# Software pipelining of the attention pass: placement of the second half of the probability-value product, its PSUM evacuation, and the split of the token-projection matmuls

A Trainium2 kernel in raw Bass, reviewed for correctness before it was run.

## The reference

~~~python
import numpy as np
import jax
import jax.numpy as jnp
def _softmax(x, axis=-1):
    return jax.nn.softmax(x, axis=axis)
def _gelu(x):
    return jax.nn.gelu(x, approximate=True)
def _silu(x):
    return jax.nn.silu(x)
def _sigmoid(x):
    return jax.nn.sigmoid(x)
def _layernorm(x, axis=-1, eps=1e-05):
    m = jnp.mean(x, axis=axis, keepdims=True)
    v = jnp.var(x, axis=axis, keepdims=True)
    return (x - m) / jnp.sqrt(v + eps)
def _scatter_add(tgt, idx, src, axis=0):
    return tgt.at[idx].add(src)
def _segment_sum(src, seg, n):
    return jax.ops.segment_sum(src, seg, n)
kernel_name = 'mk_vit_tower_cls_d1_tok_img1024_r4_d450f7'
def setup_inputs(seed: int=0):
    np.random.seed(seed)
    _w = jnp.asarray
    def _rec_inputs():
        import jax
        import jax.numpy as jnp
        _rk = jax.random.key(seed)
        x = -0.00016672 + 0.999947 * jax.random.normal(jax.random.fold_in(_rk, 1), (128, 3, 224, 224), jnp.float32)
        cls_tok = 0.02 * jax.random.normal(jax.random.fold_in(_rk, 5), (1, 1, 256), jnp.float32)
        return (x, cls_tok)
    x, cls_tok = _rec_inputs()
    def _L0_tok_setup():
        import jax, jax.numpy as jnp
        import numpy as np
        PATCH = 16
        key = jax.random.key(seed)
        k1, k2, k3 = jax.random.split(key, 3)
        B, C, H, Wd = (64, 3, 96, 96)
        patch_dim = C * PATCH * PATCH
        embed_dim = 256
        x = jax.random.normal(k1, (B, C, H, Wd), dtype=jnp.float32)
        W = jax.random.normal(k2, (embed_dim, patch_dim), dtype=jnp.float32) * patch_dim ** (-0.5)
        b = jax.random.normal(k3, (embed_dim,), dtype=jnp.float32) * 0.01
        return {'x': x, 'W': W, 'b': b}
    _L0_tok_all = _L0_tok_setup()
    _L0_tok_in = {k: v for k, v in _L0_tok_all.items() if k in ('W', 'b')}
    del _L0_tok_all
    def _L0_attn_setup():
        import jax, jax.numpy as jnp
        import numpy as np
        B, T, D = (2, 512, 256)
        H = 16
        HD = D // H
        DL = 128
        NR = 64
        EPS = 1.1920929e-07
        def _rms_norm(x, w):
            ms = jnp.mean(jnp.square(x), axis=-1, keepdims=True)
            return x * jax.lax.rsqrt(ms + EPS) * w
        key = jax.random.key(seed)
        ks = jax.random.split(key, 10)
        s = 0.02
        return {'x': jax.random.normal(ks[0], (B, T, D), dtype=jnp.float32), 'W_DQ': jax.random.normal(ks[1], (DL, HD), dtype=jnp.float32) * s, 'W_UQ': jax.random.normal(ks[2], (HD, DL), dtype=jnp.float32) * s, 'W_DKV': jax.random.normal(ks[3], (2 * DL, HD), dtype=jnp.float32) * s, 'W_UKV': jax.random.normal(ks[4], (2 * HD, 2 * DL), dtype=jnp.float32) * s, 'W_QR': jax.random.normal(ks[5], (NR, HD), dtype=jnp.float32) * s, 'W_KR': jax.random.normal(ks[6], (NR, HD), dtype=jnp.float32) * s, 'W_O': jax.random.normal(ks[7], (HD, HD), dtype=jnp.float32) * s, 'q_norm_w': jnp.ones((HD,), dtype=jnp.float32), 'k_norm_w': jnp.ones((HD,), dtype=jnp.float32)}
    _L0_attn_all = _L0_attn_setup()
    _L0_attn_in = {k: v for k, v in _L0_attn_all.items() if k in ('W_DQ', 'W_UQ', 'W_DKV', 'W_UKV', 'W_QR', 'W_KR', 'W_O', 'q_norm_w', 'k_norm_w')}
    del _L0_attn_all
    def _L0_ffn_setup():
        import jax, jax.numpy as jnp
        import numpy as np
        B, S, DIM = (4, 1024, 256)
        BASE_COUPLING = 0.1
        NUM_CYCLES = 3
        def _gelu(x):
            return jax.nn.gelu(x, approximate=False)
        def _coupling_net(h, w1, b1, w2, b2, w3, b3, w4, b4):
            h = _gelu(h @ w1 + b1)
            h = _gelu(h @ w2 + b2)
            h = _gelu(h @ w3 + b3)
            return jax.nn.sigmoid(h @ w4 + b4)
        def _global_net(h, w1, b1, w2, b2, w3, b3):
            h = _gelu(h @ w1 + b1)
            h = _gelu(h @ w2 + b2)
            return jax.nn.sigmoid(h @ w3 + b3)
        def _twist(x):
            o_r, o_i, p_r, p_i = jnp.split(x, 4, axis=-1)
            return jnp.concatenate([p_r, -p_i, -o_r, o_i], axis=-1)
        key = jax.random.key(seed)
        ks = jax.random.split(key, 9)
        d = DIM
        def w(k, fan_in, fan_out):
            return jax.random.normal(k, (fan_in, fan_out), dtype=jnp.float32) / np.sqrt(fan_in).astype(np.float32)
        inp = {'x': jax.random.normal(ks[0], (B, S, d), dtype=jnp.float32)}
        cn_dims = [(d, d), (d, d // 2), (d // 2, d // 4), (d // 4, 1)]
        for i, (a, b) in enumerate(cn_dims):
            inp[f'cn_w{i + 1}'] = w(ks[1 + i], a, b)
            inp[f'cn_b{i + 1}'] = jnp.zeros((b,), dtype=jnp.float32)
        gc_dims = [(d, d // 2), (d // 2, d // 4), (d // 4, 1)]
        for i, (a, b) in enumerate(gc_dims):
            inp[f'gc_w{i + 1}'] = w(ks[5 + i], a, b)
            inp[f'gc_b{i + 1}'] = jnp.zeros((b,), dtype=jnp.float32)
        inp['adaptive_range'] = jnp.full((1,), 0.2, dtype=jnp.float32)
        return inp
    _L0_ffn_all = _L0_ffn_setup()
    _L0_ffn_in = {k: v for k, v in _L0_ffn_all.items() if k in ('cn_w1', 'cn_b1', 'cn_w2', 'cn_b2', 'cn_w3', 'cn_b3', 'cn_w4', 'cn_b4', 'gc_w1', 'gc_b1', 'gc_w2', 'gc_b2', 'gc_w3', 'gc_b3', 'adaptive_range')}
    del _L0_ffn_all
    return {'x': x, 'cls_tok': cls_tok, 'L0_tok_W': _L0_tok_in['W'], 'L0_tok_b': _L0_tok_in['b'], 'L0_attn_W_DQ': _L0_attn_in['W_DQ'], 'L0_attn_W_UQ': _L0_attn_in['W_UQ'], 'L0_attn_W_DKV': _L0_attn_in['W_DKV'], 'L0_attn_W_UKV': _L0_attn_in['W_UKV'], 'L0_attn_W_QR': _L0_attn_in['W_QR'], 'L0_attn_W_KR': _L0_attn_in['W_KR'], 'L0_attn_W_O': _L0_attn_in['W_O'], 'L0_attn_q_norm_w': _L0_attn_in['q_norm_w'], 'L0_attn_k_norm_w': _L0_attn_in['k_norm_w'], 'L0_ffn_cn_w1': _L0_ffn_in['cn_w1'], 'L0_ffn_cn_b1': _L0_ffn_in['cn_b1'], 'L0_ffn_cn_w2': _L0_ffn_in['cn_w2'], 'L0_ffn_cn_b2': _L0_ffn_in['cn_b2'], 'L0_ffn_cn_w3': _L0_ffn_in['cn_w3'], 'L0_ffn_cn_b3': _L0_ffn_in['cn_b3'], 'L0_ffn_cn_w4': _L0_ffn_in['cn_w4'], 'L0_ffn_cn_b4': _L0_ffn_in['cn_b4'], 'L0_ffn_gc_w1': _L0_ffn_in['gc_w1'], 'L0_ffn_gc_b1': _L0_ffn_in['gc_b1'], 'L0_ffn_gc_w2': _L0_ffn_in['gc_w2'], 'L0_ffn_gc_b2': _L0_ffn_in['gc_b2'], 'L0_ffn_gc_w3': _L0_ffn_in['gc_w3'], 'L0_ffn_gc_b3': _L0_ffn_in['gc_b3'], 'L0_ffn_adaptive_range': _L0_ffn_in['adaptive_range']}
def reference(x, cls_tok, L0_tok_W, L0_tok_b, L0_attn_W_DQ, L0_attn_W_UQ, L0_attn_W_DKV, L0_attn_W_UKV, L0_attn_W_QR, L0_attn_W_KR, L0_attn_W_O, L0_attn_q_norm_w, L0_attn_k_norm_w, L0_ffn_cn_w1, L0_ffn_cn_b1, L0_ffn_cn_w2, L0_ffn_cn_b2, L0_ffn_cn_w3, L0_ffn_cn_b3, L0_ffn_cn_w4, L0_ffn_cn_b4, L0_ffn_gc_w1, L0_ffn_gc_b1, L0_ffn_gc_w2, L0_ffn_gc_b2, L0_ffn_gc_w3, L0_ffn_gc_b3, L0_ffn_adaptive_range):
    import jax
    import jax.numpy as jnp
    def _L0_tok_ref(x, W, b):
        import jax, jax.numpy as jnp
        import numpy as np
        PATCH = 16
        B, C, H, Wd = x.shape
        ph = pw = PATCH
        gh, gw = (H // ph, Wd // pw)
        patches = x.reshape(B, C, gh, ph, gw, pw)
        patches = patches.transpose(0, 2, 4, 1, 3, 5).reshape(B, gh * gw, C * ph * pw)
        out = jnp.einsum('bnp,dp->bnd', patches, W) + b
        return out
    def _L0_attn_ref(x, W_DQ, W_UQ, W_DKV, W_UKV, W_QR, W_KR, W_O, q_norm_w, k_norm_w):
        import jax, jax.numpy as jnp
        import numpy as np
        B, T, D = (2, 512, 256)
        H = 16
        HD = D // H
        DL = 128
        NR = 64
        EPS = 1.1920929e-07
        def _rms_norm(x, w):
            ms = jnp.mean(jnp.square(x), axis=-1, keepdims=True)
            return x * jax.lax.rsqrt(ms + EPS) * w
        b, t, d = x.shape
        scale = HD ** (-0.5)
        xh = x.reshape(b, t, H, HD).transpose(0, 2, 1, 3)
        c_q = jnp.einsum('bhtd,ld->bhtl', xh, W_DQ)
        q_c = jnp.einsum('bhtl,dl->bhtd', c_q, W_UQ)
        q_c_norm = _rms_norm(q_c, q_norm_w)
        q_r = jnp.einsum('bhtd,rd->bhtr', q_c_norm, W_QR)
        q = jnp.concatenate([q_c_norm, q_r], axis=-1)
        c_kv = jnp.einsum('bhtd,ld->bhtl', xh, W_DKV)
        kv = jnp.einsum('bhtl,dl->bhtd', c_kv, W_UKV)
        k_c, v_c = (kv[..., :HD], kv[..., HD:])
        k_c_norm = _rms_norm(k_c, k_norm_w)
        k_r = jnp.einsum('bhtd,rd->bhtr', xh, W_KR)
        k = jnp.concatenate([k_c_norm, k_r], axis=-1)
        scores = jnp.einsum('bhqd,bhkd->bhqk', q, k) * scale
        causal = jnp.triu(jnp.full((t, t), -jnp.inf, dtype=scores.dtype), k=1)
        attn = jax.nn.softmax(scores + causal, axis=-1)
        ctx = jnp.einsum('bhqk,bhkd->bhqd', attn, v_c)
        out = jnp.einsum('bhtd,od->bhto', ctx, W_O)
        return out.transpose(0, 2, 1, 3).reshape(b, t, d)
    def _L0_ffn_ref(x, cn_w1, cn_b1, cn_w2, cn_b2, cn_w3, cn_b3, cn_w4, cn_b4, gc_w1, gc_b1, gc_w2, gc_b2, gc_w3, gc_b3, adaptive_range):
        import jax, jax.numpy as jnp
        import numpy as np
        B, S, DIM = (4, 1024, 256)
        BASE_COUPLING = 0.1
        NUM_CYCLES = 3
        def _gelu(x):
            return jax.nn.gelu(x, approximate=False)
        def _coupling_net(h, w1, b1, w2, b2, w3, b3, w4, b4):
            h = _gelu(h @ w1 + b1)
            h = _gelu(h @ w2 + b2)
            h = _gelu(h @ w3 + b3)
            return jax.nn.sigmoid(h @ w4 + b4)
        def _global_net(h, w1, b1, w2, b2, w3, b3):
            h = _gelu(h @ w1 + b1)
            h = _gelu(h @ w2 + b2)
            return jax.nn.sigmoid(h @ w3 + b3)
        def _twist(x):
            o_r, o_i, p_r, p_i = jnp.split(x, 4, axis=-1)
            return jnp.concatenate([p_r, -p_i, -o_r, o_i], axis=-1)
        global_context = x.mean(axis=1, keepdims=True)
        gf = _global_net(global_context, gc_w1, gc_b1, gc_w2, gc_b2, gc_w3, gc_b3)
        out = x
        for _ in range(NUM_CYCLES):
            tf = _coupling_net(out, cn_w1, cn_b1, cn_w2, cn_b2, cn_w3, cn_b3, cn_w4, cn_b4)
            combined = 0.7 * gf + 0.3 * tf
            coupling = BASE_COUPLING + adaptive_range * (combined - 0.5) * 2.0
            out = out + coupling * _twist(out)
        return out
    h = _L0_tok_ref(x, L0_tok_W, L0_tok_b)
    h = jnp.concatenate([jnp.broadcast_to(cls_tok, (h.shape[0], 1, h.shape[2])), h], axis=1)
    h = h + _L0_attn_ref(_layernorm(h, axis=-1), L0_attn_W_DQ, L0_attn_W_UQ, L0_attn_W_DKV, L0_attn_W_UKV, L0_attn_W_QR, L0_attn_W_KR, L0_attn_W_O, L0_attn_q_norm_w, L0_attn_k_norm_w)
    h = h + _L0_ffn_ref(_layernorm(h, axis=-1), L0_ffn_cn_w1, L0_ffn_cn_b1, L0_ffn_cn_w2, L0_ffn_cn_b2, L0_ffn_cn_w3, L0_ffn_cn_b3, L0_ffn_cn_w4, L0_ffn_cn_b4, L0_ffn_gc_w1, L0_ffn_gc_b1, L0_ffn_gc_w2, L0_ffn_gc_b2, L0_ffn_gc_w3, L0_ffn_gc_b3, L0_ffn_adaptive_range)
    return h
_drawn_inputs = setup_inputs
def setup_inputs(seed=0):
    import zlib
    import numpy as np
    out = dict(_drawn_inputs(seed))
    spreads = {'L0_attn_q_norm_w': (1.0, 0.6),
     'L0_attn_k_norm_w': (1.0, 0.6),
     'L0_ffn_cn_b1': (0.0, 2.0),
     'L0_ffn_cn_b2': (0.0, 2.0),
     'L0_ffn_cn_b3': (0.0, 2.0),
     'L0_ffn_gc_b1': (0.0, 0.8),
     'L0_ffn_gc_b2': (0.0, 0.8)}
    factors = {'L0_tok_b': 5.527,
     'L0_attn_W_DQ': 8.0,
     'L0_attn_W_UQ': 8.0,
     'L0_attn_W_DKV': 8.0,
     'L0_attn_W_UKV': 8.0,
     'L0_attn_W_QR': 8.0,
     'L0_attn_W_KR': 8.0,
     'L0_attn_W_O': 8.0,
     'L0_ffn_cn_w1': 7.329,
     'L0_ffn_cn_w2': 7.463,
     'L0_ffn_cn_w3': 5.973,
     'L0_ffn_cn_w4': 7.032,
     'L0_ffn_gc_w1': 8.0,
     'L0_ffn_gc_w2': 8.0,
     'L0_ffn_gc_w3': 5.735}
    for name, (base, spread) in spreads.items():
        noise = np.random.default_rng([zlib.crc32(name.encode()), seed]).standard_normal(out[name].shape)
        drawn = base * np.exp(spread * noise) if base else spread * noise
        out[name] = jnp.asarray(drawn.astype(out[name].dtype))
    for name, factor in factors.items():
        out[name] = (out[name] * factor).astype(out[name].dtype)
    return out
~~~

## The kernel before

This version passed the check below.

Parts that the change does not touch are left out, as marked.

~~~python
from contextlib import ExitStack
import concourse.bass as bass
from concourse import mybir
F32 = mybir.dt.float32
BF16 = mybir.dt.bfloat16
F32R = mybir.dt.float32r
ALU = mybir.AluOpType
ACT = mybir.ActivationFunctionType
AX = mybir.AxisListType
P = 128
D = 256
FT = D // P
H = 16
HD = D // H
SLOT = 32
HG = H // 4
LN_EPS = 1e-5
RMS_EPS = 1.1920929e-07
NEG = -1e30
CYCLES = 3
LN_EXP_SET = 6
Q, K, V, R = range(4)
# ... lines 23 to 26 left out
def build(nc, a, out):
    B, _, KT, NP = a["x"].shape
    T = NP + 1
    TS = [P, T - P]
    T1 = TS[1]
    TE = T + T % 2
    E1 = TE - P
    DL = a["wdq"].shape[0]
    NR = a["wqr"].shape[0]
# ... lines 36 to 38 left out
    h1_dram = nc.dram_tensor("h1_scratch", (B, T, D), F32, kind="Internal").ap()
    ctx = ExitStack()
    with ctx:
        def sb(name, shape, dt=F32):
            return ctx.enter_context(nc.sbuf_tensor(name, shape, dt))
        def sem(name):
            return ctx.enter_context(nc.semaphore(name))
        ps = ctx.enter_context(nc.psum_tensor("ps", [P, 8, 512], F32))
        w_tok = sb("w_tok", [P, KT, D])
        tok_add = sb("tok_add", [P, 2, D])
        w_qkv = sb("w_qkv", [P, 4, 8, HD])
# ... lines 50 to 87 left out
        c_base = sb("c_base", [P, 1])
        xb = sb("xb", [P, 2, KT, T])
        h = sb("h", [P, 2, 2, D])
        h1 = sb("h1", [P, 2, 2, D])
# ... lines 92 to 123 left out
        X = sb("X", [P, 2, 3, FT, N2])
# ... lines 125 to 136 left out
        SA, SB, TT, TK, W = 0, (1, 2), (3, 4), 5, (6, 7)
        QB = (TK, W[1], TT[0], TT[1])
        KB = (SB[0], SB[1], W[0], TK)
        TOK = (SA, W[0])
        WQ = ((W[0], W[1]), (W[1], W[0]))
# ... lines 142 to 158 left out
        qkv_done = sem("qkv_done")
        qkv_ready = sem("qkv_ready")
        sq_ready = sem("sq_ready")
        ss_ready = sem("ss_ready")
# ... lines 163 to 205 left out
        PAIRS = B // 4
# ... lines 207 to 240 left out
        N_CV = 15
        N_W = 16 * (len(small_w) + 1)
# ... lines 243 to 313 left out
        def _(pool):
# ... lines 315 to 326 left out
            g.affine_select(out=mask0[:], in_=mask0[:], compare_op=ALU.is_ge, fill=NEG, base=0,
                            pattern=[[0, 4], [-1, P]], channel_multiplier=1).then_inc(s_cp, 1)
            g.affine_select(out=mask1[:], in_=mask1[:], compare_op=ALU.is_ge, fill=NEG, base=0,
                            pattern=[[0, 2], [-1, E1]], channel_multiplier=1).then_inc(s_cp, 1)
            g.affine_select(out=sign[:], in_=sign[:], compare_op=ALU.is_ge, fill=-1.0, base=P // 2 - 1,
                            pattern=[[0, 1]], channel_multiplier=-1).then_inc(s_cp, 1)
            def wait(semaphore, value):
                pool.wait_ge(semaphore, value).then_inc(pool_waits, 1)
            def norm(m, t):
                M = TS[t]
                n = m * 2 + t + 1
                wait(mv_ready, n)
                g.tensor_scalar(ve[:M, t, :], mv[:M, t, 1:2], LN_EPS, None, ALU.add).then_inc(ve_done, 1)
                pool.wait_ge(ve_done, n)
                g.tensor_tensor(rstd[:M, t, :], ve[:M, t, :], power[:M, 0:1], ALU.pow).then_inc(rstd_done, 1)
            def select(m, i):
                wait(e_done, m * 12 + 3 * i + 2)
                v = p0[:, i, :, 0:P]
                g.affine_select(out=v, in_=v, compare_op=ALU.is_ge, fill=0.0, base=0,
                                pattern=[[0, HG], [1, P]], channel_multiplier=-1).then_inc(m_done, 1)
                wait(e_done, m * 12 + 3 * i + 3)
                v = p1[:T1, i, :, :]
                g.affine_select(out=v, in_=v, compare_op=ALU.is_ge, fill=0.0, base=0,
                                pattern=[[0, HG], [1, T1]], channel_multiplier=-1).then_inc(m_done, 1)
            def residual(m, par):
                for t in range(2):
                    M = TS[t]
                    pool.wait_ge(att_ready, m * 2 + t + 1)
                    if later(m, 2):
                        pool.wait_ge(h1_stored[par], m * 16 - 16 * par + 1)
                    g.tensor_tensor(h1[:M, par, t, :], h[:M, par, t, :], att[:M, t, :], ALU.add)\
                     .then_inc(h1_ready, 1)
            def step(n, par, new, old, late):
                if late:
                    residual(n - 2, par)
                if new:
                    norm(n, 0)
                    norm(n, 1)
                if old:
                    for i in range(4):
                        select(n - 1, i)
            pool.wait_ge(s_w, N_W)
            images(pool, step)
            def norm2(i, c):
                wait(mv2_ready[c], i * 4 + 4)
                g.tensor_scalar(ve2[:, c, :], mv2[:, c, :, 1], LN_EPS, None, ALU.add).then_inc(ve2_done[c], 1)
                pool.wait_ge(ve2_done[c], i + 1)
                g.tensor_tensor(rstd2[:, c, :], ve2[:, c, :], power[:, 0:4], ALU.pow).then_inc(rstd2_done[c], 1)
            with pool.Fori(0, PAIRS) as i:
                for c in range(2):
                    norm2(i, c)
        @block.scalar
        def _(act):
            s = nc.scalar
            def copy(o, i_):
                return s.activation(o, i_, ACT.Copy)
            def exps(m, i):
                for jj in range(2):
                    act.wait_ge(t_done, m * 12 + 3 * i + jj + 1)
                    s.activation(p0[:, i, 2 * jj:2 * jj + 2, :],
                                 ps[:, TT[jj], 0:2 * TE].rearrange("p (a b) -> p a b", b=TE)[:, :, 0:T],
                                 ACT.Exp).then_inc(e_done, 1)
                act.wait_ge(t_done, m * 12 + 3 * i + 3)
                s.activation(p1[:T1, i, :, :], ps[:T1, TK, 0:4 * E1].rearrange("p (a b) -> p a b", b=E1)[:, :, 0:T1],
                             ACT.Exp).then_inc(e_done, 1)
            def hnT_copy(m, t):
                act.wait_ge(hnT_done, m * 2 + t + 1)
                a, b = t * P, t * P + TS[t]
                copy(hnT[:, :, a:b], ps[:, W[1 - t], 0:N2].rearrange("p (f n) -> p f n", f=FT)[:, :, a:b])\
                    .then_inc(hnT_ready, 1)
            def qkv_copy(m, par, t, f):
                M = TS[t]
                bank = ps[:M, WQ[t][f], :].rearrange("p (s h d) -> p s h d", s=4, d=HD)
                act.wait_ge(qkv_done, m * 4 + 2 * t + f + 1)
                s.activation(sq[:M, t, :, 8 * f:8 * f + 8, :], bank[:, Q:K + 1], ACT.Square).then_inc(sq_ready, 1)
                copy(qkv[:M, par, t, :, 8 * f:8 * f + 8, 0:HD], bank).then_inc(qkv_ready, 1)
            def rms(m, t):
                M = TS[t]
                n = m * 2 + t + 1
                act.wait_ge(ss_ready, n)
                s.activation(ls[:M, t, :], ss[:M, t, :], ACT.Ln, bias=rms_eps[:M, 0:1], scale=1.0 / HD)\
                 .then_inc(ls_ready, 1)
                act.wait_ge(ls_ready, n)
                s.activation(rs[:M, t, :], ls[:M, t, :], ACT.Exp, scale=-0.5).then_inc(rs_ready, 1)
            def q_high_part(m, par, t):
                M = TS[t]
                act.wait_ge(qk_normed, m * 2 + t + 1)
                x_ = qkv[:M, par, t, Q, :, 0:HD].rearrange("p h (o d) -> p h o d", o=1)
                copy(q2[:M, t, :, 0:3:2, :], x_.to_broadcast([M, H, 2, HD])).then_inc(q_high, 1)
            def qT_copy(m):
                for b in range(4):
                    act.wait_ge(qk_transposed, m * 8 + b + 1)
                    copy(qT[:, 2 * b:2 * b + 2, :], ps[:, QB[b], 0:2 * TE].rearrange("p (a b) -> p a b", b=TE))\
                        .then_inc(qT_ready, 1)
            def ctx1(m):
                act.wait_ge(pv_done, m * 2 + 2)
                copy(ctxT[:, 2:4, :], ps[:, W[0], 0:N2].rearrange("p (a b) -> p a b", b=T))\
                    .then_inc(ctx1_ready, 1)
            def step(n, par, new, old, late):
                if old:
                    qT_copy(n - 1)
                if new:
                    hnT_copy(n, 0)
                    qkv_copy(n, par, 0, 0)
                    qkv_copy(n, par, 0, 1)
                if old:
                    exps(n - 1, 0)
                if new:
                    hnT_copy(n, 1)
                    rms(n, 0)
                if old:
                    exps(n - 1, 1)
                if new:
                    qkv_copy(n, par, 1, 0)
                if old:
                    exps(n - 1, 2)
                if new:
                    qkv_copy(n, par, 1, 1)
                    rms(n, 1)
                    q_high_part(n, par, 0)
                if old:
                    exps(n - 1, 3)
                if new:
                    q_high_part(n, par, 1)
                if old:
                    ctx1(n - 1)
            s.add_instruction(mybir.InstLoadActFuncSet(name=nc.get_next_instruction_name(), ins=[], outs=[],
                                                       engine=s.engine, act_func_set_id=LN_EXP_SET))
            act.wait_ge(s_cv, N_CV)
            act.wait_ge(s_cp, 10)
            images(act, step)
            def x_copy(i, c):
                for f in range(FT):
                    act.wait_ge(x_done[c], i * 2 + f + 1)
                    copy(X[:, c, 0, f, :], ps[:, 4 * c + f, 0:N2]).then_inc(x_ready[c], 1)
            def gnet(i, c, l):
                act.wait_ge(g_done[c], i * 3 + l + 1)
                if l == 0:
                    s.activation(ga1[:, c, :], ps[:G1, 4 * c + 3, 0:2], ACT.Gelu, bias=gc_b1[:, 0:1],
                                 scale=1.0 / T).then_inc(g_ready[c], 1)
                elif l == 1:
                    s.activation(ga2[:, c, :], ps[:G2, 4 * c + 3, 0:2], ACT.Gelu, bias=gc_b2[:, 0:1])\
                     .then_inc(g_ready[c], 1)
                else:
                    s.activation(gth[:, c, :], ps[:, 4 * c + 3, 0:2], ACT.Tanh, bias=gc_b3[:, 1:2], scale=0.5)\
                     .then_inc(g_ready[c], 1)
            def layer(i, c, cyc, l):
                n = (i * CYCLES + cyc) * 5
                if l == 0:
                    for mt in range(2):
                        act.wait_ge(l_done[c], n + mt + 1)
                        s.activation(a1[:, c, mt, :], ps[:, 4 * c + mt, 0:N2], ACT.Gelu,
                                     bias=cn_b1[:, mt:mt + 1]).then_inc(l_ready[c], 1)
                elif l == 1:
                    act.wait_ge(l_done[c], n + 3)
                    s.activation(a2[:, c, :], ps[:, 4 * c + 2, 0:N2], ACT.Gelu, bias=cn_b2[:, 0:1])\
                     .then_inc(l_ready[c], 1)
                elif l == 2:
                    act.wait_ge(l_done[c], n + 4)
                    s.activation(a3[:, c, :], ps[:F3, 4 * c + 3, 0:N2], ACT.Gelu, bias=cn_b3[:, 0:1])\
                     .then_inc(l_ready[c], 1)
                else:
                    act.wait_ge(l_done[c], n + 5)
                    s.activation(th[:, c, :], ps[:, 4 * c + 2, 0:N2], ACT.Tanh, bias=cn_b4[:, 1:2], scale=0.5)\
                     .then_inc(l_ready[c], 1)
            def pass2(i, prev, nxt):
                for cyc in range(CYCLES):
                    last = nxt and cyc == CYCLES - 1
                    layer(i, 0, cyc, 0)
                    if last:
                        gnet(i + 1, 0, 0)
                    if cyc == 0 and prev:
                        gnet(i, 1, 2)
                    if cyc or prev:
                        layer(i if cyc else i - 1, 1, (cyc - 1) % CYCLES, 2)
                    layer(i, 0, cyc, 1)
                    if cyc or prev:
                        layer(i if cyc else i - 1, 1, (cyc - 1) % CYCLES, 3)
                    layer(i, 0, cyc, 2)
                    layer(i, 0, cyc, 3)
                    if nxt and cyc == 1:
                        x_copy(i + 1, 0)
                    if last:
                        gnet(i + 1, 0, 1)
                    layer(i, 1, cyc, 0)
                    if last:
                        gnet(i + 1, 1, 0)
                    layer(i, 1, cyc, 1)
                    if nxt and cyc == 1:
                        x_copy(i + 1, 1)
                    if last:
                        gnet(i + 1, 0, 2)
                        gnet(i + 1, 1, 1)
            for c in range(2):
                x_copy(0, c)
            for l in range(3):
                for c in range(2):
                    gnet(0, c, l)
            pairs(act, pass2)
            layer(PAIRS - 1, 1, CYCLES - 1, 2)
            layer(PAIRS - 1, 1, CYCLES - 1, 3)
        @block.vector
        def _(dve):
            v = nc.vector
            v.memset(w_qkv[:], 0.0).then_inc(s_cv, 1)
            v.memset(qkv[:], 0.0).then_inc(s_cv, 1)
            v.memset(xb[:, :, :, 0:1], 0.0).then_inc(s_cv, 1)
            v.memset(mxT[:].bitcast(F32), 0.0).then_inc(s_cv, 1)
            v.memset(q2[:].bitcast(F32), 0.0).then_inc(s_cv, 1)
            v.memset(k2[:].bitcast(F32), 0.0).then_inc(s_cv, 1)
            dve.wait_ge(s_cv, 2)
            v.memset(qkv[:, :, :, V, :, HD:HD + 1].rearrange("p a t h o -> p (a t) h o"), 1.0).then_inc(s_cv, 1)
            dve.wait_ge(s_w, N_W)
            v.tensor_scalar(wq_row[:], wq_row[:], float(HD) ** -0.5, None, ALU.mult).then_inc(s_cv, 1)
            dve.wait_ge(s_cv, 8)
            v.tensor_tensor(wk_row[:], wk_row[:], wq_row[:], ALU.mult).then_inc(s_cv, 1)
            dve.wait_ge(s_cp, 10)
            v.memset(mv2[:], 1.0).then_inc(s_cv, 1)
            v.tensor_copy(ident_b[:], ident[:]).then_inc(s_cv, 1)
            v.tensor_copy(ident_r[:], ident[:]).then_inc(s_cv, 1)
            v.tensor_copy(cn_w4r[:], cn_w4[:, 0:1].to_broadcast([F3, P]))
            v.tensor_copy(gc_w3r[:], gc_w3[:, 0:1].to_broadcast([G2, P]))
            v.tensor_scalar(cn_b4[:, 1:2], cn_b4[:, 0:1], 0.5, None, ALU.mult)
            v.tensor_scalar(gc_b3[:, 1:2], gc_b3[:, 0:1], 0.5, None, ALU.mult)
            v.tensor_scalar(c_tf[:], sign[:], ar[:, 0:1], 0.3, ALU.mult, ALU.mult).then_inc(s_cv, 1)
# ... lines 552 to 560 left out
            def embed(m, par, t):
                M = TS[t]
# ... lines 563 to 567 left out
            def stats(m, par, t):
                M = TS[t]
# ... lines 570 to 574 left out
            def hn_apply(m, par, t):
                M = TS[t]
# ... lines 577 to 582 left out
            def rms_sum(m, t):
                M = TS[t]
# ... lines 585 to 587 left out
            def rms_mul(m, par, t):
                M = TS[t]
# ... lines 590 to 606 left out
            def k_sum(m, par, t):
                M = TS[t]
# ... lines 609 to 621 left out
            def q_low_part(m, par, t):
                M = TS[t]
# ... lines 624 to 635 left out
            def attend(m):
                for t in range(2):
                    M = TS[t]
# ... lines 639 to 647 left out
            def maxima(m, i):
# ... lines 649 to 652 left out
                for jj in range(2):
                    dve.wait_ge(s_done, n + 2 + jj)
                    v.tensor_reduce(mx[:T1, 1, head(i, 2 * jj)[2]:head(i, 2 * jj + 1)[2] + 1:2],
                                    ps[:T1, SB[jj], 0:2 * TE].rearrange("p (a b) -> p a b", b=TE),
                                    AX.X, ALU.max, negate=True).then_inc(s_max, 1)
            def step(n, par, new, old, late):
                if late:
                    attend(n - 2)
                if old:
# ... lines 662 to 694 left out
            def stats2(i, c):
# ... lines 696 to 700 left out
                for k in range(4):
                    M = TS[k // 2]
                    v.bn_aggr(mv2[:M, c, k, :], st2[:M, c, k, :]).then_inc(mv2_ready[c], 1)
            def apply2(i, c, first):
# ... lines 705 to 707 left out
                for k in range(4):
                    t, n = divmod(k, 2)
                    M = TS[t]
# ... lines 711 to 743 left out
            def finish(i, c):
                dve.wait_ge(hk_loaded[c], i * 32 + 32)
                for t in range(2):
                    M = TS[t]
# ... lines 748 to 787 left out
        def _(pe):
# ... lines 789 to 803 left out
            def tok(m, par, t, ks=None):
                M = TS[t]
                for k in range(KT) if ks is None else ks:
                    mm = t_.matmul(ps[:M, TOK[t], 0:D], xb[:, par, k, t * P:t * P + M], w_tok[:, k, :],
                                   start=k == 0, stop=k == KT - 1)
                if ks is None or KT - 1 in ks:
                    mm.then_inc(tok_done, 1)
            def mx_transpose(m):
                for t in range(2):
                    M = TS[t]
                    mm = t_.transpose(ps[:H, SA, t * P:t * P + M], mx[:M, t, :], ident[:M, :M])
                mm.then_inc(mx_transposed, 1)
            def hn_transpose(m, t):
                M = TS[t]
                pe.wait_ge(hn_ready, m * 2 + t + 1)
                for f in range(FT):
                    mm = t_.transpose(ps[:, W[1 - t], f * T + t * P:f * T + t * P + M],
                                      hn[:M, t, f * P:f * P + P], ident[:M, :M])
                mm.then_inc(hnT_done, 1)
            def project(m, t, f):
                M = TS[t]
                t_.matmul(ps[:M, WQ[t][f], :], hnT[:, f, t * P:t * P + M],
                          w_qkv[:].rearrange("p s h d -> p (s h d)"), start=True, stop=True).then_inc(qkv_done, 1)
            def scoresT(m, i):
                n = m * 12 + 3 * i
                again = i > 0 or later(m, 1)
                def products(b, ks, width, keys, queries):
                    M = keys.stop - keys.start
                    for x_, k in enumerate(ks):
                        rows, j, h = head(i, k)
                        t_.matmul(ps[:M, b, x_ * width:x_ * width + width], kT[rows, j, keys], qT[rows, j, queries],
                                  start=x_ == 0, stop=False)
                def less_max(b, ks, width, keys, queries):
                    M = keys.stop - keys.start
                    for x_, k in enumerate(ks):
                        rows, j, h = head(i, k)
                        mm = t_.matmul(ps[:M, b, x_ * width:x_ * width + width],
                                       ident_r[:, h:h + 1].to_broadcast([P, M]), mxT[:, queries],
                                       start=False, stop=k == ks[-1])
                    mm.then_inc(t_done, 1)
                first = [(TT[jj], (2 * jj, 2 * jj + 1), TE, slice(0, P), slice(0, TE)) for jj in range(2)]
                second = TK, range(4), E1, slice(P, T), slice(P, TE)
                for jj in range(2):
                    if again:
                        pe.wait_ge(e_done, n - 2 + jj)
                    products(*first[jj])
                if i == 0:
                    pe.wait_ge(mxT_ready, m + 1)
                for jj in range(2):
                    less_max(*first[jj])
                if again:
                    pe.wait_ge(e_done, n)
                products(*second)
                less_max(*second)
            def pv(m, par, jj):
                pe.wait_ge(m_done, m * 8 + 4 * jj + 4)
                for j2 in range(2):
                    j = 2 * jj + j2
                    for i in range(4):
                        t_.matmul(ps[SLOT * i:SLOT * i + SLOT, W[1 - jj], j2 * T:j2 * T + T],
                                  qkv[:, par, 0, V, 4 * j + i, :], p0[:, j // 2 * 2 + i % 2, (4 * j + i) % 8 // 2, :], start=True, stop=False,
                                  tile_position=(0, SLOT * i))
                    for i in range(4):
                        mm = t_.matmul(ps[SLOT * i:SLOT * i + SLOT, W[1 - jj], j2 * T + P:j2 * T + T],
                                       qkv[:T1, par, 1, V, 4 * j + i, :], p1[:T1, j // 2 * 2 + i % 2, (4 * j + i) % 8 // 2, :], start=False, stop=True,
                                       tile_position=(0, SLOT * i))
                mm.then_inc(pv_done, 1)
            def qk_transpose(x2, banks, b):
                for j2 in range(2):
                    h = 2 * (2 * b + j2)
                    for t in range(2):
                        M = (P, E1)[t]
                        mm = t_.transpose(ps[:, banks[b], j2 * TE + t * P:j2 * TE + t * P + M].bitcast(F32R),
                                          x2[:M, t, h:h + 2, :, :].rearrange("p h s d -> p (h s d)"),
                                          ident_r[:M, :M])
                mm.then_inc(qk_transposed, 1)
            def ctx_transpose(m, t):
                M = TS[t]
                for j in range(4):
                    mm = t_.transpose(ps[:M, TT[t], j * P:j * P + P], ctxT[:, j, t * P:t * P + M], ident[:, :])
                mm.then_inc(ctx_transposed, 1)
            def scores(m, i):
                n = m * 12 + 3 * i
                if i > 0:
                    pe.wait_ge(s_max, n - 2)
                for k in range(4):
                    rows, j, h = head(i, k)
                    t_.matmul(ps[:, SA, k * P:k * P + P], qT[rows, j, 0:P], kT[rows, j, 0:P],
                              start=k == 0, stop=False)
                t_.matmul(ps[:, SA, :], ident_b[:], mask0[:].rearrange("p a b -> p (a b)"), start=False, stop=True)\
                  .then_inc(s_done, 1)
                for jj in range(2):
                    if i > 0:
                        pe.wait_ge(s_max, n - 1 + jj)
                    bank = ps[:T1, SB[jj], 0:2 * TE].rearrange("p (a b) -> p a b", b=TE)
                    for x_ in range(2):
                        rows, j, h = head(i, 2 * jj + x_)
                        t_.matmul(bank[:, x_, :], qT[rows, j, P:T], kT[rows, j, :], start=x_ == 0, stop=False)
                    t_.matmul(bank[:, :, P:TE], ident_b[:T1, :T1], mask1[:T1], start=False, stop=True)\
                      .then_inc(s_done, 1)
            cuts = (0, 2, 3, 3, 4, KT)
            TOK0 = [range(x, y) for x, y in zip(cuts, cuts[1:])]
            def step(n, par, new, old, late):
                o, opar = n - 1, 1 - par
                if new:
                    pe.wait_ge(x_loaded[par], n * 8 + 16 - 8 * par)
                    if later(n, 1):
                        pe.wait_ge(h_ready, n * 2 - 1)
                    if late:
                        pe.wait_ge(mxT_ready, n - 1)
                    tok(n, par, 0, TOK0[0])
                if late:
                    pe.wait_ge(ctx0_ready, n - 1)
                    pe.wait_ge(ctx1_ready, n - 1)
                    ctx_transpose(n - 2, 0)
                    ctx_transpose(n - 2, 1)
                if old:
                    pe.wait_ge(qkv_ready, o * 4 + 4)
                    pe.wait_ge(q2_ready, o * 2 + 2)
                    for b in range(4):
                        if late and QB[b] == TT[0]:
                            pe.wait_ge(att_ready, o * 2)
                        qk_transpose(q2, QB, b)
                        if new and b % 2:
                            tok(n, par, 0, TOK0[1 + b // 2])
                    pe.wait_ge(k2_ready, o * 2 + 2)
                    for b in range(4):
                        if KB[b] in QB:
                            pe.wait_ge(qT_ready, o * 4 + QB.index(KB[b]) + 1)
                        qk_transpose(k2, KB, b)
                        if new and b == 1:
                            tok(n, par, 0, TOK0[3])
                if new:
                    if not old:
                        tok(n, par, 0, range(TOK0[1].start, TOK0[4].start))
                    tok(n, par, 0, TOK0[4])
                if old:
                    pe.wait_ge(qT_ready, o * 4 + 4)
                    pe.wait_ge(kT_ready, o * 4 + 4)
                for i in range(4):
                    if new and i < 3:
                        tok(n, par, 1, range(i * KT // 3, (i + 1) * KT // 3))
                    if new and i == 0:
                        pe.wait_ge(h_ready, n * 2 + 1)
                    if new and i == 3:
                        hn_transpose(n, 0)
                    if old:
                        scores(o, i)
                if new:
                    if not old:
                        pe.wait_ge(s_blk, 128)
                    pe.wait_ge(h_ready, n * 2 + 2)
                    pe.wait_ge(hnT_ready, n * 2 + 1)
                    project(n, 0, 0)
                    project(n, 0, 1)
                if old:
                    pe.wait_ge(s_max, o * 12 + 12)
                    mx_transpose(o)
                    scoresT(o, 0)
                if new:
                    pe.wait_ge(qkv_ready, n * 4 + 1)
                    hn_transpose(n, 1)
                if old:
                    scoresT(o, 1)
                if new:
                    pe.wait_ge(hnT_ready, n * 2 + 2)
                    pe.wait_ge(qkv_ready, n * 4 + 2)
                    project(n, 1, 0)
                if old:
                    scoresT(o, 2)
                if new:
                    project(n, 1, 1)
                if old:
                    if new:
                        pe.wait_ge(qkv_ready, n * 4 + 3)
                    pv(o, opar, 0)
                    scoresT(o, 3)
                    if new:
                        pe.wait_ge(qkv_ready, n * 4 + 4)
                    pv(o, opar, 1)
            images(pe, step)
            def x_transpose(i, c):
                pe.wait_ge(hn2_ready[c], i * 4 + 4)
                for f in range(FT):
                    for k in range(4):
                        t, n = divmod(k, 2)
                        M = TS[t]
                        mm = t_.transpose(ps[:, 4 * c + f, n * T + t * P:n * T + t * P + M],
                                          hn2[:M, c, k, f * P:f * P + P], ident[:M, :M])
                    mm.then_inc(x_done[c], 1)
            def gnet(i, c, l):
                b = 4 * c + 3
                if l == 0:
                    pe.wait_ge(gsum_ready[c], i + 1)
                    for f in range(FT):
                        mm = t_.matmul(ps[:G1, b, 0:2], gc_w1[:, f, :], gsum[:, c, f, :], start=f == 0,
                                       stop=f == FT - 1)
                else:
                    pe.wait_ge(g_ready[c], i * 3 + l)
                    mm = t_.matmul(ps[:G2, b, 0:2], gc_w2[:], ga1[:, c, :], start=True, stop=True) if l == 1 else \
                        t_.matmul(ps[:, b, 0:2], gc_w3r[:], ga2[:, c, :], start=True, stop=True)
                mm.then_inc(g_done[c], 1)
            def layer(i, c, cyc, l, prev=True, nxt=True):
                n = (i * CYCLES + cyc) * 5
                last = cyc == CYCLES - 1
                if l == 0:
                    if last and nxt:
                        pe.wait_ge(x_ready[c], i * 2 + 4)
                    for f in range(FT):
                        if cyc:
                            pe.wait_ge((x0_new, x1_new)[f][c], i * CYCLES + cyc)
                        elif f == 0:
                            pe.wait_ge(x_ready[c], i * 2 + 2)
                        for mt in range(2):
                            mm = t_.matmul(ps[:, 4 * c + mt, 0:N2], cn_w1[:, f, mt * P:mt * P + P],
                                           X[:, c, state(cyc), f, :], start=f == 0, stop=f == FT - 1)
                            if f == FT - 1:
                                mm.then_inc(l_done[c], 1)
                elif l == 1:
                    if cyc == 0 and prev:
                        pe.wait_ge(y_ready[c], i * 2)
                    for f in range(2):
                        pe.wait_ge(l_ready[c], n + f + 1)
                        mm = t_.matmul(ps[:, 4 * c + 2, 0:N2], cn_w2[:, f, :], a1[:, c, f, :], start=f == 0, stop=f == 1)
                    mm.then_inc(l_done[c], 1)
                elif l == 2:
                    pe.wait_ge(l_ready[c], n + 3)
                    pe.wait_ge(g_ready[c], i * 3 + 6 if last and nxt and c else i * 3 + 4 if last and nxt else i * 3 + 3)
                    t_.matmul(ps[:F3, 4 * c + 3, 0:N2], cn_w3[:], a2[:, c, :], start=True, stop=True)\
                      .then_inc(l_done[c], 1)
                else:
                    pe.wait_ge(l_ready[c], n + 4)
                    t_.matmul(ps[:, 4 * c + 2, 0:N2], cn_w4r[:], a3[:, c, :], start=True, stop=True)\
                      .then_inc(l_done[c], 1)
            def y_transpose(i, c, nxt):
                pe.wait_ge(x0_new[c], i * CYCLES + CYCLES)
                pe.wait_ge(x1_new[c], i * CYCLES + CYCLES)
                if nxt:
                    pe.wait_ge(g_ready[c], i * 3 + 6)
                for t in range(2):
                    M = TS[t]
                    for n in range(2):
                        for f in range(FT):
                            mm = t_.transpose(ps[:M, 4 * c + 2 + t, n * D + f * P:n * D + f * P + P],
                                              X[:, c, state(CYCLES), f, n * T + t * P:n * T + t * P + M], ident[:, :])
                    mm.then_inc(y_done[c], 1)
            def pass2(i, prev, nxt):
                for cyc in range(CYCLES):
                    last = nxt and cyc == CYCLES - 1
                    layer(i, 0, cyc, 0, prev, nxt)
                    if last:
                        gnet(i + 1, 0, 0)
                    if cyc == 0 and prev:
                        gnet(i, 1, 2)
                        y_transpose(i - 1, 0, True)
                    if cyc or prev:
                        layer(i if cyc else i - 1, 1, (cyc - 1) % CYCLES, 2)
                    layer(i, 0, cyc, 1, prev)
                    if cyc or prev:
                        layer(i if cyc else i - 1, 1, (cyc - 1) % CYCLES, 3)
                    layer(i, 0, cyc, 2, prev, nxt)
                    layer(i, 0, cyc, 3)
                    if nxt and cyc == 1:
                        x_transpose(i + 1, 0)
                    if last:
                        gnet(i + 1, 0, 1)
                    if cyc == 0 and prev:
                        y_transpose(i - 1, 1, True)
                    layer(i, 1, cyc, 0, prev, nxt)
                    if last:
                        gnet(i + 1, 1, 0)
                    layer(i, 1, cyc, 1, prev)
                    if nxt and cyc == 1:
                        x_transpose(i + 1, 1)
                    if last:
                        gnet(i + 1, 0, 2)
                        gnet(i + 1, 1, 1)
            for c in range(2):
                x_transpose(0, c)
# ... lines 1083 to 1090 left out
def kernel(**inputs):
# ... lines 1092 to 1098 left out
    S = 16
    gh, gw = Hh // S, Ww // S
    KT = C * S * S // P
    patches = x.reshape(B, C, gh, S, gw, S).transpose(0, 1, 3, 5, 2, 4).reshape(B, KT, P, gh * gw)
    w = lay("tok_W")
    arrays = {
        "x": patches.transpose(0, 2, 1, 3),
        "cls": np.asarray(inputs["cls_tok"]).reshape(1, D),
        "w_tok": w.T.reshape(KT, P, D).transpose(1, 0, 2),
        "tok_b": lay("tok_b"),
        "wdq": lay("attn_W_DQ"), "wuqT": lay("attn_W_UQ").T,
# ... lines 1110 to 1120 left out
    for n, arr in arrays.items():
        arr = np.ascontiguousarray(arr)
        feeds[f"in_{n}"] = arr
        aps[n] = nc.dram_tensor(f"in_{n}", arr.shape, mybir.dt.from_np(arr.dtype), kind="ExternalInput").ap()
    shape = (B, gh * gw + 1, D)
    out = nc.dram_tensor("out", shape, F32, kind="ExternalOutput").ap()
# ... lines 1127 to 1130 left out
~~~

## The change

The second half of the probability-value product for an image used to close its pipeline step, where the TensorEngine had to wait for the last mask selects and the last QKV evacuation. The change carries that half into the start of the next step, behind the first token-projection matmuls of a new image, so those matmuls fill the wait. The ScalarEngine evacuation `ctx1` moves with it to the head of the next step. The token projection now issues three of its six k-slices up front to give more cover.

~~~diff
--- before.py
+++ after.py
@@ -422,8 +422,10 @@
                 act.wait_ge(pv_done, m * 2 + 2)
                 copy(ctxT[:, 2:4, :], ps[:, W[0], 0:N2].rearrange("p (a b) -> p a b", b=T))\
                     .then_inc(ctx1_ready, 1)
             def step(n, par, new, old, late):
+                if late:
+                    ctx1(n - 2)
                 if old:
                     qT_copy(n - 1)
                 if new:
                     hnT_copy(n, 0)
@@ -447,10 +449,8 @@
                 if old:
                     exps(n - 1, 3)
                 if new:
                     q_high_part(n, par, 1)
-                if old:
-                    ctx1(n - 1)
             s.add_instruction(mybir.InstLoadActFuncSet(name=nc.get_next_instruction_name(), ins=[], outs=[],
                                                        engine=s.engine, act_func_set_id=LN_EXP_SET))
             act.wait_ge(s_cv, N_CV)
             act.wait_ge(s_cp, 10)
@@ -900,9 +900,9 @@
                         rows, j, h = head(i, 2 * jj + x_)
                         t_.matmul(bank[:, x_, :], qT[rows, j, P:T], kT[rows, j, :], start=x_ == 0, stop=False)
                     t_.matmul(bank[:, :, P:TE], ident_b[:T1, :T1], mask1[:T1], start=False, stop=True)\
                       .then_inc(s_done, 1)
-            cuts = (0, 2, 3, 3, 4, KT)
+            cuts = (0, 3, 3, 3, 4, KT)
             TOK0 = [range(x, y) for x, y in zip(cuts, cuts[1:])]
             def step(n, par, new, old, late):
                 o, opar = n - 1, 1 - par
                 if new:
@@ -912,8 +912,11 @@
                     if late:
                         pe.wait_ge(mxT_ready, n - 1)
                     tok(n, par, 0, TOK0[0])
                 if late:
+                    if old:
+                        pe.wait_ge(qkv_ready, n * 4)
+                    pv(n - 2, par, 1)
                     pe.wait_ge(ctx0_ready, n - 1)
                     pe.wait_ge(ctx1_ready, n - 1)
                     ctx_transpose(n - 2, 0)
                     ctx_transpose(n - 2, 1)
@@ -977,11 +980,8 @@
                     if new:
                         pe.wait_ge(qkv_ready, n * 4 + 3)
                     pv(o, opar, 0)
                     scoresT(o, 3)
-                    if new:
-                        pe.wait_ge(qkv_ready, n * 4 + 4)
-                    pv(o, opar, 1)
             images(pe, step)
             def x_transpose(i, c):
                 pe.wait_ge(hn2_ready[c], i * 4 + 4)
                 for f in range(FT):
~~~

## The check

The check is the build for the chip, then a run in the instruction-level simulator with its race detector on. The run must end, and the outputs must be finite and agree with the reference within bounds. The ways it can end:

A. it passes
B. a data race: two accesses to the same memory (SBUF, PSUM or DRAM) that nothing orders, a PSUM bank conflict among them
C. a semaphore race: a wait that different increments can meet, or an increment or clear that is not ordered with a wait and can change what the wait sees
D. deadlock or hang: instructions wait on each other for ever, whether the build finds the cycle, the simulator stops, or the run times out
E. NaN or inf turns up in an output or on the way
F. wrong values: finite, but they differ from the reference by more than the check allows
G. a read of memory that was never written or still holds another tile's data, or an access out of bounds
H. the build refuses the kernel: no space, an operand or instruction that the hardware rules do not allow, or a check of the builder such as low-precision accumulation
I. the chip stops the program with an error

## The review, before the run

Sizes: T=197, TS=[128, 69], KT=6, B=128. Banks: SA=0, SB=1,2, TT=3,4, TK=5, W=6,7. `pv(m, par, 1)` writes bank W[0]=6.

**Bank 6 before the moved product.** Its last users in step n-1 are `tok(n-1, …, 1)`, `project(n-1, 0, 0)`, `hn_transpose(n-1, 1)` and `project(n-1, 1, 1)`. The last reader is ACT's `qkv_copy(n-1, par, 1, 1)`, the fourth of that image. The old guard was `qkv_ready, n * 4 + 4` seen from step n. The new guard `pe.wait_ge(qkv_ready, n * 4)` is (n-1)*4+4, the same count. The Square that reads the same bank precedes that copy on ACT. In the last step (late, not old) the wait is skipped, but image n-1 does not exist, so nothing projected into bank 6. The step before last (old, not new) waits for B*4=512, which is exactly what is produced. This matters because the Trainium skill's PSUM page says two engines on one bank and quadrant at once is an error.

**Bank 6 after it.** The next PE writer is `qk_transpose(k2, KB, 2)`. `pe.wait_ge(ctx1_ready, n - 1)` stands directly after the product and covers ACT's read.

**qkv, the riskiest buffer.** It has two parities, and image n-2 shares `par` with image n. The late product now reads `qkv[:, par, …, V]` in the step where ACT's `qkv_copy(n, par, 0, 0)` begins to overwrite that parity's slot. That copy waits for `qkv_done` n*4+1, raised by `project(n, 0, 0)`. PE issues that after the product, and matmuls complete in program order (Trainium skill, the TensorE page). The overwrite is ordered. The argument `par` is right, because n-2 has n's parity.

**p0/p1, single-buffered.** The product reads indices 2 and 3 of image n-2. `exps(n-1, 2)` and `exps(n-1, 3)` overwrite them only after `t_done` from `scoresT(n-1, 2)` and `scoresT(n-1, 3)`, which are later on PE. Pool's `select(n-1, …)` follows those exps. The read side waits for `m_done` (n-2)*8+8, all eight selects of that image, done in Pool's step n-1.

**ctxT.** `ctx1(n-2)` waits for `pv_done` (n-2)*2+2. That increment follows `ctx_transpose(n-3)` on PE, so the earlier reads are finished. `pv_done` still rises as 2m+1, then 2m+2, from PE alone.

**Banks 3, 4, 5.** `ctx_transpose` and `QB[0]` rely on `exps(n-2, 3)` having read them. `ctx1_ready` is still raised by ACT after those exps, and the `m_done` wait implies it too.

**Deadlock.** ACT's instruction order is unchanged, because the end of step n-1 and the start of step n are adjacent. ACT at the head of step n waits on PE's product. Before that product PE waits on `x_loaded`, `h_ready` n*2-1, `mxT_ready` n-1, `qkv_ready` n*4 and `m_done`. The engine counts come from step n-1 work, and none sits behind `ctx1(n-2)`. The load and DVE bodies are partly omitted. `x_loaded` already came before `ctx_transpose`, and a load should need an earlier `tok`.

**Coverage of images.** `late` already drives `attend`, `residual` and `ctx_transpose`, so the final late-only step must exist. Images 0 to 127 each get one product and one `ctx1`.

**Token cuts.** (0,3,3,3,4,6) gives k = 0–2, none, none, 3, 4–5. Without `old`, `range(3, 4)` fills the gap. An empty range leaves `mm` unset, but `KT - 1 in ks` is then false. The open group stays in bank 0, which nothing else touches until `scores`, behind `h_ready`.

**Second pass.** All moved work precedes `x_transpose(0, c)` on PE and `x_copy` on ACT.

**Numerics, shapes, initialisation.** Operands, start/stop flags and dtypes are the same as before. The value expressions for n-2 match those used elsewhere.

Least trusted place: the reuse of `qkv[:, par]` within the same step, which rests on PE order through `qkv_done`. It holds.

A 92%, B 3%, C 0.5%, D 2%, E 0.5%, F 1%, G 0.3%, H 0.5%, I 0.2%

Forecast: A

## The result

The version passed the check.

## Which parts matter

Each of these was run through the same check:

- the change without its part at lines 426 to 426 (from `if old:`) of the kernel before: deadlocked ("DeadlockException: Deadlock detected! / simulate(): machine quiescent with 24 timeline(s) still parked — deadlock: /   core 0 I-1444: parked on SemWait { wait: SyncWait { sync_type: semaphore, id: 149, ant_name: Some("ctx_transposed"), wait_mode: sem_ge_reg, wait_value: None, wait_reg: Some("DVE_tmp_1441") }, receive_overhead_ns: 7 }")
- the change without its part at lines 916 to 916 (from `pe.wait_ge(ctx0_ready, n - 1)`) of the kernel before: deadlocked ("DeadlockException: Deadlock detected! / simulate(): machine quiescent with 24 timeline(s) still parked — deadlock: /   core 0 I-1460: parked on SemWait { wait: SyncWait { sync_type: semaphore, id: 149, ant_name: Some("ctx_transposed"), wait_mode: sem_ge_reg, wait_value: None, wait_reg: Some("DVE_tmp_1457") }, receive_overhead_ns: 7 }")
- the change without its part at lines 981 to 983 (from `if new:`) of the kernel before: failed with a data race ("PsumBankConflict: PSUM bank conflict (core 0): Activation READ(ps) and the earlier PE WRITE(ps) both use PSUM bank 6, partitions 0-31, and nothing orders them: the earlier instruction is PE instruction #229 and engine Activation is only synchronized with PE instructions through #221. Two engines may not access one 2048-byte PSUM bank within the same 32-partition quadrant at the same time, reads included and whether or not their bytes overlap (here partitions 0-31 on PE and 0-127 on Activation): the bank is one single-ported RAM per partition and the hard")

## Why

The change moves one producer on PE and its consumer on ACT across a step boundary. By the code it holds because both ends are still issued once per image, each count stays the same, and the buffers that the late product reads are rewritten after it. The three runs with a part left out bear on this directly.

**Producer and consumer both present.** `pv` raises `pv_done` once per call, and `ctx1(m)` waits for `m * 2 + 2`. In the new order `pv(0, …, 0)` gives 1 near the end of step 1, `pv(0, …, 1)` gives 2 at the head of step 2, and `pv(1, …, 0)` gives 3.

- Without the new call of `ctx1(n - 2)`, nothing raises `ctx1_ready`. PE then stops at `pe.wait_ge(ctx1_ready, n - 1)`, where the first late step needs 1. There is no holder at all. `ctx_transpose` lies behind that wait, so the printed DVE wait on `ctx_transposed` is downstream. The run deadlocked.
- Without the new `pv(n - 2, par, 1)`, `pv_done` is 1 after step 1. In code order ACT begins step 2 with `ctx1(0)`, which needs 2. PE begins step 2 with projections, then waits for `ctx1_ready`, and reaches `pv(1, …, 0)` only later. ACT waits for that increment and PE waits for ACT. The run deadlocked.

**Exactly one producer per count.** With the old tail left in place as well, the second half runs twice. The old product already brings `pv_done` to the value `ctx1` needs. ACT may then read bank 6 while the repeated product writes it. The printed conflict fits: bank 6, 0-31 on PE is a 32-row `SLOT` output, and 0-127 on Activation matches the full-height copy of `ctx1`. Which trip the printed instructions belong to is not counted out here.

**Bank 6 before the product.** The last earlier reader is `qkv_copy(n - 1, …, 1, 1)`. The guard `pe.wait_ge(qkv_ready, n * 4)` is that image's fourth copy, the same count as before. On ACT this copy also precedes `exps(n - 2, 3)`. Pool's last selects follow those exps, and `pv` waits for them through `m_done`. So two waits appear to cover this place. Dropping the `qkv_ready` wait alone was not run.

**Bank 6 after the product.** The next PE write there is in `qk_transpose(k2, KB, b)`, behind `ctx1_ready`.

**qkv at the same parity.** Image n-2 shares `par` with image n. ACT overwrites that slot only after `qkv_done` from `project(n, 0, 0)`, which PE issues after the late product. Passing `opar` would have read image n-1's values. Not run.

**p0 and p1.** The product reads indices 2 and 3. `exps(n - 1, 2)` rewrites index 2 only after `t_done` from `scoresT(n - 1, 2)`, later on PE.

**Wrong image index.** `ctx1(n - 1)` at the head would wait for 2n, which the product of step n+1 supplies. By code order PE's step n could not get past its own `ctx1_ready` wait. Not run.

**Not settled.** The new `cuts` were not tested apart from the rest. The code gives each k-slice once, in rising order. The body of `images` and parts of DVE and the loads are left out, so the step flags there are known only through the passing run. No timing is shown.

## On a chip

No run on a chip is shown, so correct results there, and any gain from moving the product, remain open. The ordering of the `qkv` slot, of `p0` and `p1`, and of `ctxT` rests on matmuls completing in program order, which the Trainium skill's TensorE page reports from traces. For the rest the support is the code and the simulator alone.

## The review in hindsight

The forecast was right. The deciding step was to treat the move as two ends of one handshake: ACT's order is unchanged because "the end of step n-1 and the start of step n are adjacent", and `pv_done` "still rises as 2m+1, then 2m+2, from PE alone". The three runs with a part left out break exactly these points: no consumer, no producer, or one producer too many.

The place it trusted least, reuse of `qkv[:, par]` within the step, was closed by code order through `project(n, 0, 0)` and `qkv_done`. No run isolates that place, so the pass is consistent with the argument without testing it alone.

For bank 6 before the product the review rests on the `qkv_ready` count and checks it at the last steps, which is sound. It did not remark that the `m_done` wait inside `pv` also comes after the same ACT copy in code order. That makes the guard look doubly covered and changes nothing in the verdict.

## What to carry to other kernels

When a producer is moved across a pipeline-step boundary, check that it and its consumer are each issued exactly once per image. Here each missing end deadlocked, and the doubled producer ended in a PSUM bank conflict; by the code, the consumer's count was met too early. Then recompute every wait value with the new step index, and for each reused buffer, single or double, find the instruction that orders the late read before the next write to the same slot.
